# A change to a kernel

A Trainium2 kernel in raw Bass. Each change is traced through the code before it is run; then its result is given, and at the end why.

## The inputs

From the reference program:

~~~python
kernel_name = 'mk_gnn_ffn_d4_gnn_r32_24a8f5'
~~~

The reference program's inputs, by name, type and shape:

~~~text
x: float32 [3125, 256]
src: int32 [50000]
dst: int32 [50000]
edge_attr_64: float32 [50000, 64]
L0_gnn_W_fc: float32 [256, 256]
L0_gnn_W_e: float32 [64, 256]
L0_gnn_attn_h: float32 [8, 32]
L0_gnn_attn_e: float32 [8, 32]
L0_gnn_attn_t: float32 [8, 32]
L0_gnn_bias: float32 [8, 32]
L0_ffn_Wr: float32 [256, 8]
L0_ffn_br: float32 [8]
L0_ffn_W1: float32 [8, 256, 256]
L0_ffn_b1: float32 [8, 256]
L0_ffn_g1: float32 [8, 256]
L0_ffn_be1: float32 [8, 256]
L0_ffn_m1: float32 [8, 256]
L0_ffn_v1: float32 [8, 256]
L0_ffn_W2: float32 [8, 256, 256]
L0_ffn_b2: float32 [8, 256]
L0_ffn_g2: float32 [8, 256]
L0_ffn_be2: float32 [8, 256]
L0_ffn_m2: float32 [8, 256]
L0_ffn_v2: float32 [8, 256]
L0_ffn_Wo: float32 [8, 256, 256]
L0_ffn_bo: float32 [8, 256]
L1_gnn_Wq: float32 [256, 256]
L1_gnn_bq: float32 [256]
L1_gnn_Wk: float32 [256, 256]
L1_gnn_bk: float32 [256]
L1_gnn_Wv: float32 [256, 256]
L1_gnn_bv: float32 [256]
L1_gnn_Ws: float32 [256, 256]
L1_gnn_bs: float32 [256]
L1_gnn_Wl: float32 [3, 256, 256]
L1_gnn_bl: float32 [3, 256]
L1_gnn_Wr: float32 [3, 256, 256]
L1_gnn_gamma: float32 [3, 256]
L1_gnn_beta: float32 [3, 256]
L1_gnn_alpha_res: float32 []
L1_ffn_Wg: float32 [256, 8]
L1_ffn_bg: float32 [8]
L1_ffn_bias: float32 [8]
L1_ffn_W1: float32 [8, 256, 512]
L1_ffn_b1: float32 [8, 512]
L1_ffn_W2: float32 [8, 512, 256]
L1_ffn_b2: float32 [8, 256]
L2_gnn_W: float32 [256, 256]
L2_gnn_att_src: float32 [4, 64]
L2_gnn_att_dst: float32 [4, 64]
L2_gnn_bias: float32 [256]
L2_ffn_router_w: float32 [8, 256]
L2_ffn_w1: float32 [8, 256, 256]
L2_ffn_b1: float32 [8, 256]
L2_ffn_w2: float32 [8, 256, 256]
L2_ffn_b2: float32 [8, 256]
L3_gnn_W_in: float32 [256, 256]
L3_gnn_b_in: float32 [256]
L3_gnn_W_u0: float32 [320, 256]
L3_gnn_b_u0: float32 [256]
L3_gnn_W_u1: float32 [320, 256]
L3_gnn_b_u1: float32 [256]
L3_gnn_W_ro: float32 [256, 256]
L3_gnn_b_ro: float32 [256]
L3_ffn_W_fx: float32 [256, 512]
L3_ffn_b_fx: float32 [512]
L3_ffn_W_x: float32 [256, 512]
L3_ffn_b_x: float32 [512]
L3_ffn_W_slice: float32 [64, 64]
L3_ffn_b_slice: float32 [64]
L3_ffn_W_q: float32 [64, 64]
L3_ffn_W_k: float32 [64, 64]
L3_ffn_W_v: float32 [64, 64]
L3_ffn_W_out: float32 [512, 256]
L3_ffn_b_out: float32 [256]
L3_ffn_temperature: float32 [1, 8, 1, 1]
~~~

## The kernel

This version passes the check below. Parts that the changes do not touch are left out, as marked.

~~~python
from contextlib import ExitStack
import numpy as np
import concourse.bass as bass
from concourse import mybir
ALU = mybir.AluOpType
ACT = mybir.ActivationFunctionType
F32 = mybir.dt.float32
F32R = mybir.dt.float32r
BF16 = mybir.dt.bfloat16
I32 = mybir.dt.int32
U32 = mybir.dt.uint32
AX_X = mybir.AxisListType.X
ds = bass.ds
P = 128
N = 3125
NT = -(-N // P)
NP_ = NT * P
E = 50000
D = 256
KD = D // P
EA = 64
STEPS = 416
GROUPS = 4
SPG = STEPS // GROUPS
SLOTS = STEPS * P
ROWS = -(-E // P) + 1
EP = ROWS * P
RG = ROWS // 4
ER, EC = 125, E // 125
BIG = 1.0e30
NE = 8
CH = 5
TOK = CH * P
assert STEPS >= ROWS - 1 + NT - 1 and NT % CH == 0
AC = 272
W = 16
# ... lines 37 to 43 stand in the diff
LOOPS = STEPS // W
GP = Q * P
assert ROWS % 4 == 0 and EP <= SLOTS
assert EC % BK == 0 and (NT + 1) * CB + P * BK < 1 << 24
assert ES >= (2 * NP_ + NE * (P - 1)) // P and ES % 3 == 0
assert STEPS % W == 0 and W == 4 * Q
class Order:
    def __init__(self, eng, sem, start=0):
        self.eng, self.sem, self.at = eng, sem, start
    def then(self, ins):
        ins.then_inc(self.sem, 1)
        self.at = self.at + 1
        return ins
    def wait(self):
        self.eng.wait_ge(self.sem, self.at)
    def link(self, ins):
        self.then(ins)
        self.wait()
class Phase:
    def __init__(self, nc):
        self.nc, self.ctx, self.sems = nc, ExitStack(), []
    def __enter__(self):
        return self
    def sem(self, name):
        s = self.nc.alloc_semaphore(name + "_" + str(self.nc.next_id()))
        self.sems.append(s)
        return s
    def sb(self, name, shape, dt):
        return self.ctx.enter_context(self.nc.sbuf_tensor(name + "_" + str(self.nc.next_id()), shape, dt))
    def ps(self, name, shape, dt=F32):
        return self.ctx.enter_context(self.nc.psum_tensor(name + "_" + str(self.nc.next_id()), shape, dt))
# ... lines 75 to 81 left out
def edge_steps(nc, g):
    with Phase(nc) as ph:
        sb, ps, sem = ph.sb, ph.ps, ph.sem
# ... lines 85 to 88 left out
        ones = sb("ones", [P, P], F32)
# ... lines 90 to 93 left out
        rows = sb("rows", [P, 2, NT], F32)
# ... lines 95 to 110 left out
        loaded, consts, counted, summed, done, own, stored, gown = (
            sem(x) for x in ("loaded", "consts", "counted", "summed", "done", "own", "stored", "gown"))
        with nc.Block() as block:
# ... lines 114 to 127 left out
            def _(pool):
                o = Order(pool, gown)
                o.then(nc.gpsimd.memset(ones[:], 1.0))
# ... lines 131 to 141 left out
            def _(dve):
# ... lines 143 to 158 left out
                o.link(v.tensor_copy(rows[:], rows_i[:]))
                o.link(v.scalar_tensor_tensor(span[:], rows[:, 1, :], 1.0, rows[:, 0, :], ALU.add, ALU.subtract))
                o.link(v.scalar_tensor_tensor(nst[:], inside[:], 0.0, span[:], ALU.is_gt, ALU.mult))
                o.link(v.tensor_tensor_scan(cum[:], ones[:, 0:NT], nst[:], 0.0, ALU.mult, ALU.add))
                o.link(v.tensor_sub(first[:], cum[:], nst[:]))
                o.link(v.tensor_sub(base[:, 1:NT + 1], rows[:, 0, :], first[:]))
# ... lines 165 to 176 left out
            def _(pe):
                pe.wait_ge(counted, 1)
                nc.tensor.matmul(cnt_ps[:], ones[0:ER, :], cnt[:], start=True, stop=True).then_inc(summed, 1)
def slot_tables(nc, g):
    with Phase(nc) as ph:
        sb, ps, sem = ph.sb, ph.ps, ph.sem
# ... lines 183 to 200 left out
        with nc.Block() as block:
# ... lines 202 to 208 left out
            def _(sp):
                sp.dma_start(row_i[:], g.row_dram.partition_broadcast(P)).then_inc(row_in, 16)
                sp.wait_ge(tabbed, 2)
                sp.wait_ge(fr, 1)
                sp.dma_start(g.loc_slots.rearrange("(g p l) -> p g l", g=GROUPS, l=P), loc_h[:]).then_inc(loc_out, 16)
                sp.dma_start(g.slo_slots.rearrange("(g p l) -> p g l", g=GROUPS, l=P), slo_h[:]).then_inc(loc_out, 16)
# ... lines 215 to 228 left out
            def _(dve):
# ... lines 230 to 242 left out
                for q in range(GROUPS):
                    o.then(v.tensor_scalar(loc[:, q, :], dst[:, q, :], g.node0_b[:, q:q + 1], None, ALU.subtract))
# ... lines 245 to 281 left out
def pair_places(nc, g):
    with Phase(nc) as ph:
        sb, sem = ph.sb, ph.sem
# ... lines 285 to 289 left out
        with nc.Block() as block:
# ... lines 291 to 307 left out
            def _(dve):
# ... lines 309 to 326 left out
                o.link(v.tensor_scalar(part[:], row[:], g.pidx[0:ER, :], None, ALU.subtract))
# ... lines 328 to 352 left out
def node_rows(nc, g, srcs, w_drams, cols, bias, sinks, ln=False, xn=None, xt=None, relu_add=None, heads=None, puts=(0, 0), early=()):
# ... lines 354 to 357 left out
    by_act = bias is None
    with Phase(nc) as ph:
        sb, ps, sem = ph.sb, ph.ps, ph.sem
        w = sb("w", [P, S, KD, max(cols, 8)], F32)
        brow = sb("brow", [P, max(cols, 8)], F32)
        rows = sb("rows", [P, 2 * CH, D], F32) if ln and xn is None else None
# ... lines 364 to 371 left out
        w_in, own, rows_set, var_set, std_set, turned, taken, multiplied, summed, evacuated, stored = (sem(x) for x in (
            "w_in", "own", "rows_set", "var_set", "std_set", "turned", "taken", "multiplied", "summed", "evacuated", "stored"))
# ... lines 374 to 378 left out
        loads = 16 * (len(w_drams) + (1 if bias is not None else 0))
        stores = [(res, table) for _, _, res, table in sinks if table is not None]
        def normal(n):
            if xn is not None:
                return xn[:, n, :]
            return rows[:, n % (2 * CH), :]
# ... lines 385 to 388 left out
        with nc.Block() as block:
# ... lines 390 to 394 left out
            def _(sp):
                for wd, s_, c0 in w_drams:
                    sp.dma_start(w[:, s_, :, c0:c0 + wd.shape[1]], by_partition(wd)).then_inc(w_in, 16)
                for q, att in enumerate(per_head):
                    sp.dma_start(head_rows[q][:], att.partition_broadcast(P)).then_inc(head_in, 16)
                if bias is not None:
                    sp.dma_start(brow[:, 0:cols], bias.partition_broadcast(P)).then_inc(w_in, 16)
                for to, of, landed in early:
                    sp.dma_start(to, of).then_inc(landed, 16)
                for i in range(NT // CH if stores else 0):
                    sp.wait_ge(evacuated, i * CH + CH)
                    for res, table in stores:
                        sp.dma_start(tile_rows(table[i * TOK:(i + 1) * TOK, :]), res[:, i * CH:(i + 1) * CH, :]).then_inc(stored, 16)
# ... lines 408 to 412 left out
            def _(dve):
                v = nc.vector
                o = Order(dve, own)
                def spread(i):
# ... lines 417 to 424 left out
                def center(i):
# ... lines 426 to 430 left out
                    for j in range(CH):
                        n = i * CH + j
                        v.tensor_scalar(normal(n), srcs[0][:, n, :], mv[:, b, j, 0:1], rstd[:, b, j:j + 1],
                                        ALU.subtract, ALU.mult).then_inc(rows_set, 1)
# ... lines 435 to 534 left out
def loaded(nc, engine, row, at, n, top):
    _, values = nc.values_load_multi_w_load_instructions(
        row[0:1, ds(at, n)], engines=(engine,), min_val=0, max_val=top,
        skip_runtime_bounds_check_because="the step tables are clamped to this range where they are made")
    return values
class Ring:
    def __init__(self, nc, ph, g, name, width):
        self.nc, self.g = nc, g
        self.rows = ph.sb(f"{name}_rows", [P, W, width], F32)
        self.got = [ph.sem(f"{name}_got{b}") for b in range(Q)]
    def program(self, pool, table, used, at, kept=None):
        for n in range(STEPS // Q):
# ... lines 547 to 550 left out
            for j in range(Q):
                self.nc.gpsimd.indirect_dma_start(
                    out=self.rows[:, (n % Q) * Q + j, :], out_offset=None, in_=table,
                    in_offset=bass.IndirectOffsetOnAxis(ap=self.g.src_a[:, n * Q + j:n * Q + j + 1], axis=0)
                ).then_inc(self.got[n % Q], 16)
def edge_sum(nc, g, table, acc, extra, heads=0):
    X = extra.shape[2] if extra is not None else 0
    C = D + X
    with Phase(nc) as ph:
        sb, ps, sem = ph.sb, ph.ps, ph.sem
# ... lines 561 to 563 left out
        far = sb("far", [P, 2, Q, P], F32) if X else None
        msg = sb("msg", [P, 2, Q, C], F32) if X else None
        ps_a = ps("ps_a", [P, 8, 512])
        zeroed, sel_set, extra_set, msg_set, summed, added, far_set = (sem(x) for x in (
            "zeroed", "sel_set", "extra_set", "msg_set", "summed", "added", "far_set"))
        share = 16 if table is None else 64
        with nc.Block() as block:
            @block.gpsimd
            def _(pool):
                if table is not None:
                    ring.program(pool, table, summed, lambda n: n * Q + Q + 8)
                for n in range(STEPS // Q if table is None else 0):
# ... lines 576 to 578 left out
                    nc.gpsimd.tensor_tensor(
                        msg[:, b % 2, :, 0:D].rearrange("p j (h d) -> p j h d", h=heads),
                        ring.rows[:, b * Q:(b + 1) * Q, :].rearrange("p j (h d) -> p j h d", h=heads),
# ... lines 582 to 584 left out
            def _(sp):
                for n in range(STEPS // Q if table is None else 0):
# ... lines 587 to 589 left out
                    sp.dma_start(ring.rows[:, b * Q:(b + 1) * Q, :].rearrange("p j d -> p (j d)"), g.slot_rows[n]
                                 ).then_inc(ring.got[b], 16)
            @block.vector
            def _(dve):
# ... lines 594 to 598 left out
                def prepare(i, b):
                    at = ds(i * W + b * Q, Q)
                    v.tensor_tensor(sel[:, b % 2, :, :], g.lane[:].unsqueeze(1).broadcast_to([P, Q, P]),
                                    g.loc_a[:, at].unsqueeze(2).broadcast_to([P, Q, P]), ALU.is_equal).then_inc(sel_set, 1)
                def add(i, b):
                    tiles = loaded(nc, mybir.EngineType.DVE, g.tile_row, i * W + b * Q, Q, NT - 1)
                    for j in range(Q):
# ... lines 606 to 608 left out
                        to = (odd if j % 2 else acc)[:, ds(tiles[j], 1), 0:C].rearrange("p a c -> p (a c)")
                        v.tensor_tensor(to, to, ps_a[:, n % 8, 0:C], ALU.add).then_inc(added, 1)
# ... lines 611 to 626 left out
            def _(act):
                def measure(n):
                    if n >= 2:
                        act.wait_ge(sel_set, n - 1)
                    for j in range(Q):
                        ins = nc.scalar.activation(far[:, n % 2, j, :], g.lane[:], ACT.Abs, scale=-1.0,
                                                   bias=g.loc_a[:, n * Q + j:n * Q + j + 1])
                    ins.then_inc(far_set, 1)
                if X:
                    measure(0)
                    for n in range(STEPS // Q):
# ... lines 638 to 641 left out
                        act.wait_ge(far_set, n + 1)
                        nc.scalar.activation(sel[:, n % 2, :, :], far[:, n % 2, :, :], ACT.Relu, scale=-1.0, bias=1.0).then_inc(sel_set, 1)
            @block.tensor
            def _(pe):
                pe.sem_inc(summed, 8)
                with nc.tensor.Fori(0, LOOPS) as i:
                    for b in range(Q):
                        pe.wait_ge(sel_set, i * Q + b + 1)
# ... lines 650 to 654 left out
                        for j in range(Q):
                            n = b * Q + j
                            rhs = msg[:, b % 2, j, :] if X else ring.rows[:, n, :]
                            pe.wait_ge(added, i * W + n + 1)
                            nc.tensor.matmul(ps_a[:, n % 8, 0:C], sel[:, b % 2, j, :], rhs, start=True, stop=True).then_inc(summed, 1)
def edge_logits(nc, g, table, width, node_cols, logits, value0, key0, second=None, attr_w=None, dot_scale=None, pairs=False):
    C = node_cols.shape[2]
    H = logits.shape[2]
    with Phase(nc) as ph:
        sb, ps, sem = ph.sb, ph.ps, ph.sem
        ring = Ring(nc, ph, g, "logit", width)
        locs = sb("locs", [P, Q, GP], BF16)
        sel_t = sb("sel_t", [P, 2, Q, P], F32)
# ... lines 668 to 670 left out
        ps_b = ps("ps_b", [P, 2, 2 if C > P else 1, 512])
        locs_in = [sem(f"locs_in{b}") for b in range(Q)]
        att_in = [sem(f"att_in{b}") for b in range(Q)] if attr_w is not None else None
        kept = [sem(f"kept{b}") for b in range(Q)]
        sel_set, made, read, own, merged, dumped = (sem(x) for x in ("sel_set", "made", "read", "own", "merged", "dumped"))
# ... lines 676 to 679 left out
        def product(b, j):
            if C > P:
                return ps_b[:, b % 2, j // 2, (j % 2) * 256:(j % 2) * 256 + C]
            return ps_b[:, b % 2, 0, j * P:j * P + C]
        with nc.Block() as block:
            @block.gpsimd
            def _(pool):
# ... lines 687 to 689 left out
                ring.program(pool, table, read, lambda n: n + 3, kept)
            @block.sync
            def _(sp):
                with nc.sync.Fori(0, LOOPS) as i:
                    for b in range(Q):
                        sp.wait_ge(sel_set, i * Q + b + 1)
                        sp.dma_start(locs[:, b, :], g.loc_slots[ds(i * (W * P) + b * GP, GP)].partition_broadcast(P)
                                     ).then_inc(locs_in[b], 16)
                        if attr_w is not None:
                            rows = loaded(nc, mybir.EngineType.SP, g.row_row, i * W + b * Q, Q, ROWS - 1)
                            sp.wait_ge(made, i * Q + b + 1)
                            for j in range(Q):
                                sp.dma_start(att[:, b * Q + j, :], g.ins["attr_t"][ds(rows[j], 1), :, :].rearrange("a e l -> (a e) l")
                                             ).then_inc(att_in[b], 16)
            @block.scalar
            def _(act):
                for n in range(STEPS // Q):
                    b = n % Q
                    act.wait_ge(ring.got[b], (n // Q) * 64 + 64)
                    act.dma_start(g.slot_rows[n].rearrange("p (j d) -> p j d", d=D),
                                  ring.rows[:, b * Q:(b + 1) * Q, value0:value0 + D]).then_inc(kept[b], 16)
# ... lines 711 to 719 left out
            def _(dve):
                v = nc.vector
                dve.sem_inc(sel_set, 4)
                dve.sem_inc(read, 2)
                o = Order(dve, merged)
                def select(n):
                    b = n % Q
                    dve.wait_ge(locs_in[b], (n // Q) * 16 + 16)
                    v.tensor_scalar(sel_t[:, b % 2, :, :].rearrange("p j e -> p (j e)"), locs[:, b, :],
                                    g.pidx[:], None, ALU.is_equal).then_inc(sel_set, 1)
                def combine(n):
# ... lines 731 to 734 left out
                    if dot_scale:
                        for j in range(Q):
                            ins = v.tensor_tensor_reduce(prod[:, j, :], ring.rows[:, b * Q + j, key0:key0 + D], product(b, j),
# ... lines 738 to 740 left out
                        v.tensor_copy(at, total[:, b % 2, :, :]).then_inc(read, 1)
                    else:
                        both = ps_b[:, b % 2, 0, :].rearrange("p (j c) -> p j c", c=P)
                        v.tensor_tensor(total[:, b % 2, :, :], ring.rows[:, b * Q:(b + 1) * Q, key0:key0 + H],
# ... lines 745 to 748 left out
                        v.scalar_tensor_tensor(at, total[:, b % 2, :, :], 0.2, total[:, b % 2, :, :], ALU.mult, ALU.max
                                               ).then_inc(read, 1)
# ... lines 751 to 791 left out
            def _(pe):
                pe.sem_inc(made, 4)
                with nc.tensor.Fori(0, LOOPS) as i:
                    for b in range(Q):
                        tiles = loaded(nc, mybir.EngineType.PE, g.tile_row, i * W + b * Q, Q, NT - 1)
                        pe.wait_ge(sel_set, i * Q + b + 5)
                        pe.wait_ge(read, i * Q + b + 1)
                        if attr_w is not None:
                            pe.wait_ge(att_in[b], i * 64 + 64)
                        for j in range(Q):
                            ins = nc.tensor.matmul(product(b, j), sel_t[:, b % 2, j, :],
                                                   node_cols[:, ds(tiles[j], 1), :].rearrange("p a c -> p (a c)"),
                                                   start=True, stop=attr_w is None)
                            if attr_w is not None:
                                ins = nc.tensor.matmul(product(b, j), att[:, b * Q + j, :], attr_w, start=False, stop=True)
                        ins.then_inc(made, 1)
class Late:
    def __init__(self, nc, ph, g):
        self.nc, self.g = nc, g
        self.rows = ph.sb("late_rows", [P, W, D], F32)
        self.got = [ph.sem(f"late_got{b}") for b in range(Q)]
        self.kept = [ph.sem(f"late_kept{b}") for b in range(Q)]
    def gather(self, pool, n):
        b = n % Q
        if n >= Q:
            pool.wait_ge(self.kept[b], 16 * (n // Q))
        for j in range(Q):
            self.nc.gpsimd.indirect_dma_start(
                out=self.rows[:, b * Q + j, :], out_offset=None, in_=self.g.tab,
                in_offset=bass.IndirectOffsetOnAxis(ap=self.g.src_a[:, n * Q + j:n * Q + j + 1], axis=0)
            ).then_inc(self.got[b], 16)
    def store(self, sp, n):
        b = n % Q
        sp.wait_ge(self.got[b], 64 * (n // Q) + 64)
        sp.dma_start(self.g.slot_rows[n], self.rows[:, b * Q:(b + 1) * Q, :].rearrange("p j d -> p (j d)")).then_inc(self.kept[b], 16)
def table_logits(nc, g, late, gathers, a_s, node_cols, logits, second):
    H = logits.shape[2]
# ... lines 829 to 846 stand in the diff
                nc.gpsimd.iota(lane[:], [[1, NT], [0, H]], 0, 0, allow_small_or_imprecise_dtypes=True).then_inc(laned, 1)
                for n in range(gathers):
                    late.gather(pool, n)
            @block.sync
            def _(sp):
                kept = 0
# ... lines 853 to 863 stand in the diff
                while kept < gathers - 1:
                    late.store(sp, kept)
                    kept += 1
# ... lines 867 to 879 stand in the diff
                        measure(n + 1)
                    act.wait_ge(far_set, n + 1)
                    if n >= 2:
                        act.wait_ge(made, n - 1)
# ... lines 884 to 890 stand in the diff
                    pe.wait_ge(from_set, n + 1)
                    if n >= 2:
# ... lines 893 to 911 stand in the diff
                    if n >= 2:
                        dve.wait_ge(parted, n - 1)
                    for j in range(Q):
                        ins = v.scalar_tensor_tensor(picked[:, n % 2, j, :, :].rearrange("p t h -> p (t h)"), lane[:].rearrange("p t h -> p (t h)"),
                                                     hi[:, n * Q + j:n * Q + j + 1], ps_a[:, n % 2, j * NT * H:(j + 1) * NT * H],
                                                     ALU.is_equal, ALU.mult)
                    ins.then_inc(chosen, 1)
                def gather_up(n):
                    dve.wait_ge(chosen, n + 1)
                    if n >= 2:
                        dve.wait_ge(summed, n - 1)
                    v.tensor_reduce(part[:, n % 2, :, :], picked[:, n % 2, :, :, :].rearrange("p j t h -> p j h t"), AX_X, ALU.add
                                    ).then_inc(parted, 1)
                def add(n):
                    both = ps_b[:, n % 2, :].rearrange("p (j c) -> p j c", c=P)
                    v.tensor_copy(second[:, n * Q:n * Q + Q, :], both[:, :, H:2 * H])
                    dve.wait_ge(parted, n + 1)
                    if n >= 2:
                        dve.wait_ge(read, n - 1)
                    v.tensor_tensor(total[:, n % 2, :, :], part[:, n % 2, :, :], both[:, :, 0:H], ALU.add).then_inc(summed, 1)
                def leak(n):
# ... lines 933 to 943 stand in the diff
                    if n + 1 < SG:
                        select(n + 1)
                    choose(n)
                    if n:
                        leak(n - 1)
                    gather_up(n)
                    add(n)
                leak(SG - 1)
def late_sum(nc, g, late, have, acc, extra, heads):
# ... lines 953 to 959 stand in the diff
        at[by_pool[n]] += 1
        place.append(at[by_pool[n]])
    with Phase(nc) as ph:
        sb, ps, sem = ph.sb, ph.ps, ph.sem
        rows = sb("sum_rows", [P, W, D], F32)
        odd = sb("odd", [P, NT, C], F32)
        sel, far = (sb(n, [P, 2, Q, P], F32) for n in ("sel", "far"))
        msg = sb("msg", [P, 2, Q, C], F32)
        ps_a = ps("ps_a", [P, 8, 512])
        rows_in = [sem(f"rows_in{b}") for b in range(Q)]
        zeroed, sel_set, extra_set, msg_v, msg_p, summed, added, far_set = (sem(x) for x in (
            "zeroed", "sel_set", "extra_set", "msg_v", "msg_p", "summed", "added", "far_set"))
        def product(eng, n):
            b = n % Q
            return eng.tensor_tensor(
                msg[:, n % 2, :, 0:D].rearrange("p j (h d) -> p j h d", h=heads),
                rows[:, b * Q:(b + 1) * Q, :].rearrange("p j (h d) -> p j h d", h=heads),
                extra[:, n * Q:n * Q + Q, 0:heads].unsqueeze(3).broadcast_to([P, Q, heads, D // heads]), ALU.mult)
        with nc.Block() as block:
            @block.gpsimd
            def _(pool):
                done = have
                for n in range(SG):
                    if n == FIRST - 1:
                        for done in range(have, min(have + AHEAD, SG)):
                            late.gather(pool, done)
                        done = min(have + AHEAD, SG)
                    if by_pool[n]:
                        if done < SG:
                            late.gather(pool, done)
                            done += 1
                        pool.wait_ge(rows_in[n % Q], 16 * (n // Q) + 16)
# ... lines 992 to 995 left out
            def _(sp):
                kept = have - 1
                for n in range(SG):
                    while kept < SG and kept < (have - 1 + AHEAD * n // FIRST if n < FIRST else have + AHEAD - 1 + (n - FIRST) // 3):
# ... lines 1000 to 1007 left out
                    sp.dma_start(rows[:, (n % Q) * Q:(n % Q + 1) * Q, :].rearrange("p j d -> p (j d)"), g.slot_rows[n]).then_inc(rows_in[n % Q], 16)
            @block.scalar
            def _(act):
                def measure(n):
                    if n >= 2:
                        act.wait_ge(sel_set, n - 1)
                    for j in range(Q):
                        ins = nc.scalar.activation(far[:, n % 2, j, :], g.lane[:], ACT.Abs, scale=-1.0,
                                                   bias=g.loc_a[:, n * Q + j:n * Q + j + 1])
                    ins.then_inc(far_set, 1)
                measure(0)
                for n in range(SG):
                    if n + 1 < SG:
# ... lines 1021 to 1024 left out
                    act.wait_ge(far_set, n + 1)
                    nc.scalar.activation(sel[:, n % 2, :, :], far[:, n % 2, :, :], ACT.Relu, scale=-1.0, bias=1.0).then_inc(sel_set, 1)
            @block.tensor
            def _(pe):
                for n in range(SG):
                    pe.wait_ge(sel_set, n + 1)
# ... lines 1031 to 1035 left out
                    for j in range(Q):
# ... lines 1037 to 1039 left out
                        nc.tensor.matmul(ps_a[:, s % 8, 0:C], sel[:, n % 2, j, :], msg[:, n % 2, j, :], start=True, stop=True).then_inc(summed, 1)
            @block.vector
            def _(dve):
                v = nc.vector
                def multiply(n):
                    if not by_pool[n]:
                        dve.wait_ge(rows_in[n % Q], 16 * (n // Q) + 16)
# ... lines 1047 to 1049 left out
                def add(n):
                    tiles = loaded(nc, mybir.EngineType.DVE, g.tile_row, n * Q, Q, NT - 1)
                    for j in range(Q):
# ... lines 1053 to 1056 left out
                        to = (odd if j % 2 else acc)[:, ds(tiles[j], 1), 0:C].rearrange("p a c -> p (a c)")
                        v.tensor_tensor(to, to, ps_a[:, s % 8, 0:C], ALU.add).then_inc(added, 1)
# ... lines 1059 to 1062 left out
                for n in range(SG):
                    if n + 1 < SG:
# ... lines 1065 to 1068 left out
def segment_max(nc, g, logits, maxima, H, puts=(0, 0), late=None, gathers=(0, 0)):
# ... lines 1070 to 1073 left out
    with Phase(nc) as ph:
        sb, ps, sem = ph.sb, ph.ps, ph.sem
# ... lines 1076 to 1087 left out
        ps_s = ps("ps_s", [P, 512])
        cut_in, own, laid, turned, kept, ended, lined, carried, begun, topped, back, taken = (sem(x) for x in (
            "cut_in", "own", "laid", "turned", "kept", "ended", "lined", "carried", "begun", "topped", "back", "taken"))
        with nc.Block() as block:
# ... lines 1092 to 1101 left out
            def _(sp):
                for c in range(C):
                    at = g.cut_slots[c * S:c * S + S + 1]
                    sp.dma_start(cut[c * H:(c + 1) * H, :], at.partition_broadcast(H)).then_inc(cut_in, 16)
# ... lines 1106 to 1110 left out
            def _(pe):
# ... lines 1112 to 1125 left out
                for n in range(2):
                    ins = t.transpose(ps_s[0:CH_, n:n + 1], given[:, n, :, :].rearrange("a c h -> a (c h)"), g.ident[0:1, 0:1])
# ... lines 1128 to 1152 left out
            def _(dve):
# ... lines 1154 to 1175 left out
                o.link(v.tensor_copy(start[:], ps_s[0:CH_, 0:2]))
                o.link(v.tensor_tensor_scan(fwd[:], cut[:, 0:S], lt[:], start[:, 0:1], ALU.add, ALU.max))
                v.tensor_tensor_scan(bwd[:, ::-1], cut[:, S:0:-1], fwd[:, ::-1], start[:, 1:2], ALU.add, ALU.max).then_inc(topped, 1)
def mean_layers(nc, g, h, hr, rdeg, w, rows):
# ... lines 1180 to 1182 left out
    with Phase(nc) as ph:
        sb, ps, sem = ph.sb, ph.ps, ph.sem
# ... lines 1185 to 1191 left out
        ps_a = ps("ps_a", [P, 2, 512])
# ... lines 1193 to 1195 left out
        based, used, summed, sel_set, whole, halved, combined, rectified, turned, taken, made, split, spread, final = (sem(x) for x in (
            "based", "used", "summed", "sel_set", "whole", "halved", "combined", "rectified", "turned", "taken", "made", "split", "spread", "final"))
        both = lambda a: a.rearrange("p s d -> p (s d)")
        with nc.Block() as block:
# ... lines 1200 to 1214 left out
            def _(pe):
# ... lines 1216 to 1223 left out
                def project(p):
                    pe.wait_ge(taken, p + 1)
                    if p >= 2:
                        pe.wait_ge(spread, p - 1)
# ... lines 1228 to 1230 left out
                for l in range(L):
# ... lines 1232 to 1237 left out
                    for i in range(T):
# ... lines 1239 to 1241 left out
                        for n in range(NT):
                            k = q * CH + n // CH
                            if i == 0:
                                pe.wait_ge(spread, NT * l + n + 1)
                            if n % CH == 0:
                                pe.wait_ge(blocks_in[k % RC], 16 * (k // RC) + 16)
                            ins = nc.tensor.matmul(ps_a[:, q % 2, :], blocks[:, k % RC, n % CH, :], both(side[:, n, :, :]),
# ... lines 1249 to 1255 left out
                        else:
                            pe.wait_ge(sel_set, l * NT + i)
                            pe.wait_ge(combined, l * T + 1)
                            nc.tensor.matmul(ps_a[:, q % 2, :], sel[:, i % 2, :], both(shared[:]), start=False, stop=True
# ... lines 1260 to 1274 left out
            def _(dve):
                v = nc.vector
                def evacuate(p):
# ... lines 1278 to 1280 left out
                    v.tensor_tensor(hr[:, t, :], ps_o[:, p % 2, D:2 * D], rows[:, p // NT, :], ALU.add)
                    dve.wait_ge(split, p + 1)
                    v.tensor_tensor(side[:, t, 1, :], ps_o[:, p % 2, 0:D], side[:, t, 0, :].bitcast(F32), ALU.subtract).then_inc(spread, 1)
                def choose(l, t):
                    if l or t >= 2:
                        dve.wait_ge(summed, l * T + t if t >= 2 else l * T)
                    v.tensor_scalar(sel[:, (t + 1) % 2, :], g.lane[:], behind[:, t:t + 1], None, ALU.is_equal).then_inc(sel_set, 1)
                def add_halves(l):
                    q = l * T
                    dve.wait_ge(summed, q + 1)
                    v.tensor_copy(new[:, 0, :], ps_a[:, q % 2, 0:D]).then_inc(whole, 1)
                    dve.wait_ge(whole, 2 * l + 1)
                    v.tensor_tensor(new[:, 1, :], new[:, 0, :], ps_a[:, q % 2, D:2 * D], ALU.add).then_inc(whole, 1)
# ... lines 1294 to 1296 left out
                    v.tensor_tensor(shared[:, 1, :], new[:, 1, :], shared[:, 0, :].bitcast(F32), ALU.subtract).then_inc(combined, 1)
# ... lines 1298 to 1351 left out
def experts(nc, g, xt, hidden, w_last, b_last, wts, ws, w_in):
# ... lines 1353 to 1366 left out
    with Phase(nc) as ph:
        sb, ps, sem = ph.sb, ph.ps, ph.sem
# ... lines 1369 to 1374 left out
        b_in, made, shaped, made_y, added, stored, wc_in, based = (sem(x) for x in (
            "b_in", "made", "shaped", "made_y", "added", "stored", "wc_in", "based"))
        with nc.Block() as block:
# ... lines 1378 to 1420 left out
            def _(act):
                with nc.scalar.Fori(0, NT // CH) as i:
                    for n, (e, l, m, h) in enumerate(inner):
# ... lines 1424 to 1427 left out
                        nc.scalar.activation(hid[l][:, e % 2, m, h * HF:(h + 1) * HF], ps_h[:, n % 4, 0:HF], func,
                                             bias=biases[:, e, m:m + 1],
                                             scale=scales[:, e, m:m + 1] if scales is not None else 1.0).then_inc(shaped, 1)
            @block.vector
            def _(dve):
                v = nc.vector
                dve.wait_ge(b_in, 16)
                with nc.vector.Fori(0, NT // CH) as i:
                    dve.wait_ge(added, i * NO)
                    v.tensor_copy(wc[:], wts[:, ds(i * CH, CH), :]).then_inc(wc_in, 1)
# ... lines 1438 to 1469 left out
def gnn0(nc, g):
    with Phase(nc) as ph:
        sb = ph.sb
# ... lines 1473 to 1492 left out
        bias = sb("bias", [P, D], F32)
# ... lines 1494 to 1513 left out
        sb = ph.sb
# ... lines 1515 to 1537 left out
def top2(nc, g, w, oh, oh2, w0, w1, bias_rows=()):
    with Phase(nc) as ph:
        sb = ph.sb
        iota = sb("iota", [P, NE], F32)
        eq, rest = (sb(n, [P, NT, NE], F32) for n in ("eq", "rest"))
        m1, idx = (sb(n, [P, NT], F32) for n in ("m1", "idx"))
        rows = [sb(f"row{n}", [P, NE], F32) for n in range(len(bias_rows))]
# ... lines 1545 to 1566 left out
def assign_slots(nc, g, oh, oh2, slot, eid):
    with Phase(nc) as ph:
        sb, ps, sem = ph.sb, ph.ps, ph.sem
        before, ones = sb("before", [P, P], F32), sb("ones", [P, P], F32)
# ... lines 1571 to 1579 left out
        own, chosen, counted = sem("own"), sem("chosen"), sem("counted")
        flat = lambda a: a.rearrange("p a b -> p (a b)")
        with nc.Block() as block:
            @block.vector
            def _(dve):
# ... lines 1585 to 1589 left out
                dve.sem_inc(chosen, 1)
# ... lines 1591 to 1613 left out
            def _(pe):
                pe.wait_ge(chosen, 1)
# ... lines 1616 to 1618 left out
def routed_experts(nc, g, xn, w_first, func, b1, w_last, b_last, slot, eid, w0, w1, skip=False):
    F = w_first.shape[2]
    M = F // P
    R = 3
    with Phase(nc) as ph:
        sb, ps, sem = ph.sb, ph.ps, ph.sem
# ... lines 1625 to 1639 left out
        w_in, placed, turned, taken, made, shaped, made_y, added, mixed = (sem(x) for x in (
            "w_in", "placed", "turned", "taken", "made", "shaped", "made_y", "added", "mixed"))
# ... lines 1642 to 1644 left out
        with nc.Block() as block:
# ... lines 1646 to 1665 left out
            def _(sp):
                for e in range(NE):
                    sp.dma_start(wl[:, e, :, :], by_partition(w_last[e])).then_inc(w_in, 16)
                for e in range(NE):
                    sp.dma_start(b_out[:, e, :], b_last[e].partition_broadcast(P)).then_inc(w_in, 16)
# ... lines 1671 to 1673 left out
                def load(i, j):
                    sp.dma_start(xs[:, j, :], g.moe_x[ds((i * R + j) * P, P), :]).then_inc(xs_in[j], 16)
                def load_first(j, e):
                    sp.dma_start(wf[:, j, :, :], w_first[ds(e, 1), :, :].rearrange("a (k p) c -> p (a k) c", p=P)).then_inc(wf_in[j], 16)
# ... lines 1678 to 1733 left out
            def _(act):
# ... lines 1735 to 1742 left out
                def shape(i, j, e):
# ... lines 1744 to 1746 left out
                    for m in range(M):
                        ins = a.activation(hid[:, j, m, :], ps_h[:, j, m * P:(m + 1) * P], func,
                                           bias=b1[0][:, ds(e, 1), m:m + 1].rearrange("p a c -> p (a c)"))
# ... lines 1750 to 1792 left out
        sb = ph.sb
# ... lines 1794 to 1848 left out
        sb = ph.sb
# ... lines 1850 to 1859 left out
def gnn2(nc, g):
    with Phase(nc) as ph:
        sb = ph.sb
        hw = sb("hw", [P, NT, D], F32)
        cols = sb("cols", [P, NT, 8], F32)
        a_s = sb("a_s", [P, NT, 4], F32)
        extra = sb("extra", [P, STEPS, 9], F32)
        late = Late(nc, ph, g)
        adst, loop, rows = cols[:, :, 0:4], cols[:, :, 4:8], hw[:]
# ... lines 1869 to 1886 left out
        late_sum(nc, g, late, LATE[1], acc, extra, heads=4)
        bias = sb("bias", [P, D], F32)
# ... lines 1889 to 1911 left out
        sb = ph.sb
# ... lines 1913 to 1922 left out
def edge_max(nc, g, table, w_dram, hv):
    with Phase(nc) as ph:
        sb, ps, sem = ph.sb, ph.ps, ph.sem
        rows = sb("max_rows", [P, W, D], F32)
# ... lines 1927 to 1934 left out
        ps_b = ps("ps_b", [P, 2, 512])
# ... lines 1936 to 1939 left out
        w_in, zeroed, made, mixed, turned, ran, returned, taken = (sem(x) for x in (
            "w_in", "zeroed", "made", "mixed", "turned", "ran", "returned", "taken"))
        with nc.Block() as block:
# ... lines 1943 to 1954 left out
            def _(sp):
                sp.dma_start(w[:], w_dram).then_inc(w_in, 16)
                for n in range(RG):
# ... lines 1958 to 1964 left out
                    sp.dma_start(same[:, b, :], g.same_rows[n * GP:(n + 1) * GP].partition_broadcast(P)).then_inc(same_in[b], 16)
# ... lines 1966 to 2009 left out
            def _(act):
                for n in range(RG):
# ... lines 2012 to 2014 left out
                    for k in range(2):
                        act.wait_ge(returned, 2 * n + k + 1)
                        s = b * Q + 2 * k
                        nc.scalar.activation(back[:, s:s + 2, :].rearrange("p j d -> p (j d)"), ps_b[:, k, :], ACT.Copy).then_inc(taken, 1)
# ... lines 2019 to 2056 left out
        sb, sem = ph.sb, ph.sem
# ... lines 2058 to 2075 left out
        sb = ph.sb
# ... lines 2077 to 2083 left out
def ffn3(nc, g):
    H, G, C = 8, 64, 64
    M = H // 2
    with Phase(nc) as ph:
        sb = ph.sb
# ... lines 2089 to 2098 left out
def slice_weights(nc, g, ph, wt, tok, H, G, C, M):
    sb = ph.sb
# ... lines 2101 to 2106 left out
    with Phase(nc) as p2:
        sb, ps, sem = p2.sb, p2.ps, p2.sem
# ... lines 2109 to 2114 left out
        ps_b = ps("ps_b", [P, 512])
        clear, w_in, wx_in, small_in, turned, taken, spread, made, own, placed = (sem(x) for x in (
            "clear", "w_in", "wx_in", "small_in", "turned", "taken", "spread", "made", "own", "placed"))
        with nc.Block() as block:
# ... lines 2119 to 2134 left out
            def _(pe):
# ... lines 2136 to 2141 left out
                pe.wait_ge(spread, 1)
# ... lines 2143 to 2156 left out
            def _(dve):
# ... lines 2158 to 2160 left out
                v.tensor_copy(bx_bc[:], bx[:].unsqueeze(2).broadcast_to([P, M, P])).then_inc(spread, 1)
# ... lines 2162 to 2174 left out
    with Phase(nc) as p2:
        sb, ps, sem = p2.sb, p2.ps, p2.sem
# ... lines 2177 to 2180 left out
        ps_l, ps_s = ps("ps_l", [P, 2, 512]), ps("ps_s", [P, M, 512])
        ps_f, ps_t = ps("ps_f", [P, 512]), ps("ps_t", [P, 512])
        ones, lmade, added, peaked, zset, eset, fmade, fset, wset, tmade, ttaken, smade, summed, turned_over, ended = (
            sem(x) for x in ("ones", "lmade", "added", "peaked", "zset", "eset", "fmade", "fset", "wset", "tmade", "ttaken",
                             "smade", "summed", "turned_over", "ended"))
        flat = lambda a: a.rearrange("p h n -> p (h n)")
        with nc.Block() as block:
# ... lines 2188 to 2219 left out
            def _(act):
# ... lines 2221 to 2229 left out
                act.wait_ge(ones, 1)
# ... lines 2231 to 2240 left out
            def _(dve):
                v = nc.vector
                def add(t):
# ... lines 2244 to 2246 left out
                    v.tensor_tensor(flat(z[:, t % 3, :, :]), ps_l[:, t % 2, :], bz[:], ALU.add).then_inc(added, 1)
# ... lines 2248 to 2250 left out
                def shift(t):
                    dve.wait_ge(peaked, t + 1)
                    zb = z[:, t % 3, :, :]
                    v.tensor_tensor(zb, zb, top[:, t % 3, :].unsqueeze(2).broadcast_to([P, H, G]), ALU.subtract).then_inc(zset, 1)
# ... lines 2255 to 2271 left out
                v.memset(fx[:], 1.0).then_inc(ones, 1)
# ... lines 2273 to 2288 left out
                for m in range(M):
                    v.tensor_copy(tok[:, m, :], ps_s[:, m, 0:P + 1]).then_inc(ended, 1)
# ... lines 2291 to 2294 left out
def slice_attention(nc, g, ph, tok, mix, H, G, C, M):
    sb, ps, sem = ph.sb, ph.ps, ph.sem
# ... lines 2297 to 2308 left out
    bias = sb("bias", [P, D], F32)
    w_in, own, pe_own, b_in = sem("w_in"), sem("own"), sem("pe_own"), sem("b_in")
    flat = lambda a: a.rearrange("p h g -> p (h g)")
    with nc.Block() as block:
# ... lines 2313 to 2317 left out
        def _(sp):
            sp.dma_start(bias[:], row_bc(g.ins["L3_ffn_b_out"])).then_inc(b_in, 16)
# ... lines 2320 to 2396 left out
    ps, sem = ph.ps, ph.sem
    ps_o = ps("ps_o", [P, 8, 512])
    made, added, stored = (sem(x) for x in ("made", "added", "stored"))
# ... lines 2400 to 2420 left out
def build(nc, ins, out, first=0, last=8):
    g = Net()
    g.ins, g.out = ins, out
# ... lines 2424 to 2426 left out
        def sb(name, shape, dt=F32):
            return ctx.enter_context(nc.sbuf_tensor(name, shape, dt))
# ... lines 2429 to 2431 left out
        g.loc_slots = dram("loc_slots", [SLOTS], BF16)
        g.slo_slots = dram("slo_slots", [SLOTS], BF16)
# ... lines 2434 to 2510 left out
    ins = {k[3:]: nc.dram_tensor(k, a.shape, mybir.dt.from_np(a.dtype), kind="ExternalInput").ap()
           for k, a in arrays.items()}
# ... lines 2513 to 2516 left out
~~~

## The check

Each version is built for the chip and then run in the instruction-level simulator with its race detector on. The run must end, and the outputs must be finite and agree with the reference within bounds. A version can fail by a data race, a semaphore race, a deadlock, NaN or inf, wrong values, a read of memory that it has not written, or a refusal by the build. The simulator fills memory that was never written with NaN and refuses most reads of bytes that still belong to an earlier tile.

## Change 1, to the kernel above

~~~diff
--- before.py
+++ after.py
@@ -37,7 +37,7 @@
 Q = 4
 ES = 57
 BK = 40
-LATE = (66, 75)
+LATE = (55, 64)
 PUT0, PUT1, PUT2 = 24, 54, 360
 CN = NT * P
 CB = P * CN
@@ -829,18 +829,21 @@
     SG = STEPS // Q
     with Phase(nc) as ph:
         sb, ps, sem = ph.sb, ph.ps, ph.sem
-        locs, slos = sb("locs", [P, Q, GP], BF16), sb("slos", [P, Q, GP], BF16)
-        sel_t, far, from_t = (sb(n, [P, 2, Q, P], F32) for n in ("sel_t", "far", "from_t"))
+        rows = sb("rows", [1, Q, 2, GP], BF16)
+        ones = sb("ones", [1, P], BF16)
+        sel_t, far, from_t = (sb(n, [P, 2, Q, P], BF16) for n in ("sel_t", "far", "from_t"))
+        table = sb("table", [P, 3, NT, H], BF16)
+        columns = sb("columns", [P, NT, 3, 2 * H], BF16)
+        left, rest = sb("left", [P, 2, NT, H], F32), sb("rest", [P, 2, NT, 2 * H], F32)
         hi_i, hi = sb("hi_i", [P, STEPS], I32), sb("hi", [P, STEPS], F32)
         lane = sb("lane", [P, NT, H], F32)
         minus = sb("minus", [P, 1], F32)
         picked = sb("picked", [P, 2, Q, NT, H], F32)
         part, total = (sb(n, [P, 2, Q, H], F32) for n in ("part", "total"))
-        ps_a, ps_b = ps("ps_a", [P, 2, 512]), ps("ps_b", [P, 2, 512])
-        locs_in = [sem(f"locs_in{b}") for b in range(Q)]
-        slos_in = [sem(f"slos_in{b}") for b in range(Q)]
-        ready, laned, sel_set, far_set, from_set, made, chosen, parted, copied, summed, read = (sem(x) for x in (
-            "ready", "laned", "sel_set", "far_set", "from_set", "made", "chosen", "parted", "copied", "summed", "read"))
+        ps_a, ps_b, ps_l, ps_s = (ps(n, [P, 2, 512]) for n in ("ps_a", "ps_b", "ps_l", "ps_s"))
+        rows_in = [sem(f"rows_in{b}") for b in range(Q)]
+        ready, laned, thirds, sel_set, far_set, from_set, made, chosen, parted, copied, summed, read, spread = (sem(x) for x in (
+            "ready", "laned", "thirds", "sel_set", "far_set", "from_set", "made", "chosen", "parted", "copied", "summed", "read", "spread"))
         with nc.Block() as block:
             @block.gpsimd
             def _(pool):
@@ -853,11 +856,9 @@
                 for n in range(SG):
                     b = n % Q
                     if n >= Q:
-                        sp.wait_ge(sel_set, n - Q + 1)
-                    sp.dma_start(locs[:, b, :], g.loc_slots[n * GP:(n + 1) * GP].partition_broadcast(P)).then_inc(locs_in[b], 16)
-                    if n >= Q:
-                        sp.wait_ge(far_set, n - Q + 1)
-                    sp.dma_start(slos[:, b, :], g.slo_slots[n * GP:(n + 1) * GP].partition_broadcast(P)).then_inc(slos_in[b], 16)
+                        sp.wait_ge(spread, n - Q + 1)
+                    sp.dma_start(rows[:, b, 0, :], g.loc_slots[n * GP:(n + 1) * GP].rearrange("(a n) -> a n", a=1)).then_inc(rows_in[b], 16)
+                    sp.dma_start(rows[:, b, 1, :], g.slo_slots[n * GP:(n + 1) * GP].rearrange("(a n) -> a n", a=1)).then_inc(rows_in[b], 16)
                     while kept < min(gathers - 1, (n - 6) * gathers // SG):
                         late.store(sp, kept)
                         kept += 1
@@ -867,13 +868,12 @@
             @block.scalar
             def _(act):
                 def measure(n):
-                    b = n % Q
-                    act.wait_ge(slos_in[b], 16 * (n // Q) + 16)
+                    act.wait_ge(spread, n + 1)
                     if n >= 2:
                         act.wait_ge(from_set, n - 1)
-                    nc.scalar.activation(far[:, n % 2, :, :].rearrange("p j e -> p (j e)"), slos[:, b, :], ACT.Abs, bias=minus[:]
+                    nc.scalar.activation(far[:, n % 2, :, :].rearrange("p j e -> p (j e)"), ps_s[:, n % 2, :], ACT.Abs, bias=minus[:]
                                          ).then_inc(far_set, 1)
-                act.wait_ge(ready, 1)
+                act.wait_ge(ready, 2)
                 measure(0)
                 for n in range(SG):
                     if n + 1 < SG:
@@ -884,7 +884,18 @@
                     nc.scalar.activation(from_t[:, n % 2, :, :], far[:, n % 2, :, :], ACT.Relu, scale=-1.0, bias=1.0).then_inc(from_set, 1)
             @block.tensor
             def _(pe):
-                table = a_s.rearrange("p t h -> p (t h)")
+                def broadcast(n):
+                    b = n % Q
+                    pe.wait_ge(rows_in[b], 32 * (n // Q) + 32)
+                    if n >= 2:
+                        pe.wait_ge(sel_set, n - 1)
+                        pe.wait_ge(far_set, n - 1)
+                    nc.tensor.matmul(ps_l[:, n % 2, :], ones[:], rows[:, b, 0, :], start=True, stop=True)
+                    nc.tensor.matmul(ps_s[:, n % 2, :], ones[:], rows[:, b, 1, :], start=True, stop=True).then_inc(spread, 1)
+                pe.wait_ge(ready, 1)
+                broadcast(0)
+                broadcast(1)
+                pe.wait_ge(thirds, 10)
                 for n in range(SG):
                     tiles = loaded(nc, mybir.EngineType.PE, g.tile_row, n * Q, Q, NT - 1)
                     pe.wait_ge(sel_set, n + 1)
@@ -893,19 +904,24 @@
                         pe.wait_ge(chosen, n - 1)
                         pe.wait_ge(summed, n - 1)
                     for j in range(Q):
-                        nc.tensor.matmul(ps_a[:, n % 2, j * NT * H:(j + 1) * NT * H], from_t[:, n % 2, j, :], table, start=True, stop=True)
-                        ins = nc.tensor.matmul(ps_b[:, n % 2, j * P:j * P + 2 * H], sel_t[:, n % 2, j, :],
-                                               node_cols[:, ds(tiles[j], 1), :].rearrange("p a c -> p (a c)"), start=True, stop=True)
+                        for c in range(3):
+                            nc.tensor.matmul(ps_a[:, n % 2, j * NT * H:(j + 1) * NT * H], from_t[:, n % 2, j, :],
+                                             table[:, c, :, :].rearrange("p t h -> p (t h)"), start=c == 0, stop=c == 2)
+                        for c in range(3):
+                            ins = nc.tensor.matmul(ps_b[:, n % 2, j * P:j * P + 2 * H], sel_t[:, n % 2, j, :],
+                                                   columns[:, ds(tiles[j], 1), c, :].rearrange("p a c -> p (a c)"),
+                                                   start=c == 0, stop=c == 2)
                     ins.then_inc(made, 1)
+                    if n + 2 < SG:
+                        broadcast(n + 2)
             @block.vector
             def _(dve):
                 v = nc.vector
                 def select(n):
-                    b = n % Q
-                    dve.wait_ge(locs_in[b], 16 * (n // Q) + 16)
+                    dve.wait_ge(spread, n + 1)
                     if n >= 2:
                         dve.wait_ge(made, n - 1)
-                    v.tensor_scalar(sel_t[:, n % 2, :, :].rearrange("p j e -> p (j e)"), locs[:, b, :],
+                    v.tensor_scalar(sel_t[:, n % 2, :, :].rearrange("p j e -> p (j e)"), ps_l[:, n % 2, :],
                                     g.pidx[:], None, ALU.is_equal).then_inc(sel_set, 1)
                 def choose(n):
                     dve.wait_ge(made, n + 1)
@@ -933,11 +949,26 @@
                     dve.wait_ge(summed, n + 1)
                     v.scalar_tensor_tensor(logits[:, n * Q:n * Q + Q, :], total[:, n % 2, :, :], 0.2, total[:, n % 2, :, :], ALU.mult, ALU.max
                                            ).then_inc(read, 1)
+                v.memset(ones[:], 1.0).then_inc(ready, 1)
                 v.tensor_scalar(minus[:], g.pidx[:], -1.0, None, ALU.mult).then_inc(ready, 1)
                 v.tensor_scalar(hi_i[:], g.src_a[:], 7, None, ALU.arith_shift_right).then_inc(ready, 1)
-                dve.wait_ge(ready, 2)
+                dve.wait_ge(ready, 3)
                 v.tensor_copy(hi[:], hi_i[:]).then_inc(ready, 1)
-                dve.wait_ge(ready, 3)
+                v.tensor_copy(table[:, 0, :, :], a_s).then_inc(thirds, 1)
+                v.tensor_copy(columns[:, :, 0, :], node_cols[:]).then_inc(thirds, 1)
+                dve.wait_ge(thirds, 2)
+                v.tensor_tensor(left[:, 0, :, :], a_s, table[:, 0, :, :], ALU.subtract).then_inc(thirds, 1)
+                v.tensor_tensor(rest[:, 0, :, :], node_cols[:], columns[:, :, 0, :], ALU.subtract).then_inc(thirds, 1)
+                dve.wait_ge(thirds, 4)
+                v.tensor_copy(table[:, 1, :, :], left[:, 0, :, :]).then_inc(thirds, 1)
+                v.tensor_copy(columns[:, :, 1, :], rest[:, 0, :, :]).then_inc(thirds, 1)
+                dve.wait_ge(thirds, 6)
+                v.tensor_tensor(left[:, 1, :, :], left[:, 0, :, :], table[:, 1, :, :], ALU.subtract).then_inc(thirds, 1)
+                v.tensor_tensor(rest[:, 1, :, :], rest[:, 0, :, :], columns[:, :, 1, :], ALU.subtract).then_inc(thirds, 1)
+                dve.wait_ge(thirds, 8)
+                v.tensor_copy(table[:, 2, :, :], left[:, 1, :, :]).then_inc(thirds, 1)
+                v.tensor_copy(columns[:, :, 2, :], rest[:, 1, :, :]).then_inc(thirds, 1)
+                dve.wait_ge(ready, 4)
                 dve.wait_ge(laned, 1)
                 select(0)
                 for n in range(SG):
@@ -953,7 +984,7 @@
     X = extra.shape[2]
     C = D + X
     SG = STEPS // Q
-    FIRST, AHEAD = 24, 12
+    FIRST, AHEAD = 24, 14
     by_pool = [n >= FIRST and n % 3 == 2 for n in range(SG)]
     place, at = [], [0, 0]
     for n in range(SG):
~~~

### Trace

1. Hunks in order.
 - `LATE` goes from (66, 75) to (55, 64): the gather counts that `gnn2` hands out, `LATE[1]` being `have` in `late_sum`.
 - `table_logits` buffers: `locs`, `slos` go; `rows` [1,4,2,512] BF16, `ones`, `table`, `columns`, `left`, `rest` come; `sel_t`, `far`, `from_t` become BF16; PSUM gains `ps_l`, `ps_s`; semaphores `rows_in`, `thirds`, `spread` come, `locs_in`, `slos_in` go.
 - SP loads one row per table instead of a partition broadcast.
 - ACT reads `ps_s`; its `ready` wait is 2.
 - PE gains `broadcast(n)` and triple matmuls.
 - DVE reads `ps_l`, and builds three BF16 pieces of each table.
 - `late_sum`: `AHEAD` goes from 12 to 14.

2. Space. PSUM: four tensors of [P, 2, 512] F32 are 4 × 4096 = 16384 B, exactly 8 banks. `edge_sum` and `late_sum` also take all 8 banks in their phases, and the printed `gnn2` lines hold no PSUM. SBUF: removed 8192 for the two tables and 6144 by the BF16 narrowing; added 8192 + 256 + 600 + 1200 + 800 + 1600 = 12648. The net is 1688 B less, before padding. It fits.

3. Operands. `broadcast` multiplies `ones` [1,128] by `rows[:, b, 0, :]` [1,512], both BF16 on partition 0, into 512 fp32 columns, one bank. The Trainium skill's PSUM page limits one output to one bank, and this is one. ACT reads one PSUM tensor; DVE reads `ps_l` with the `g.pidx[:]` scalar. Both engines may read PSUM. `columns[:, ds(tiles[j], 1), c, :]` has a size-1 dim of step 24 before 8 contiguous elements; the first piece's destination is [P,25,8] against `node_cols` with 8 columns. The output is 8 wide, as before. Can the size-1 dim be merged? `b1[0][:, ds(e, 1), m:m + 1].rearrange("p a c -> p (a c)")` merges a size-1 dim whose step is M, so that form already builds.

4. Values. Lane numbers 0 to 127 and their differences are exact in BF16; 1 − |d| clipped is 0 or 1. Multiplying a row by 1.0 in fp32 returns it. `table` pieces: round, subtract, round, subtract, round, so three 8-bit pieces cover a 24-bit mantissa and the three products add in fp32. Does a later `start` damage an earlier sum? For each j the three `ps_a` matmuls finish before the `ps_b` ones and before j+1; the next `start` clears bits, not data, of a closed group. The sums stand.

5. Set-up counts. `ready`: memset 1, `minus` 2, `hi_i` 3, `hi` 4, all from DVE. PE waits 1 for `ones`, ACT waits 2 for `minus`, DVE waits 3 before reading `hi_i` and 4 before the loop. `thirds`: increments in pairs, 2, 4, 6, 8, 10; DVE waits 2, 4, 6, 8 between dependent pairs and PE waits 10. Each piece is written before it is read.

6. Row loads. Two DMAs add 32 to `rows_in[b]` per trip, and `broadcast(n)` waits `32 * (n // Q) + 32`: n=0 wants 32, n=4 wants 64, n=103 wants 832. Could a partial count from the next trip satisfy it? SP waits `spread, n - Q + 1` before refilling slot b, so n=4 starts after `broadcast(0)` completed. No mixing, and the old row is already read.

7. PSUM reuse. `broadcast(2)` writes bank 0 of `ps_l` and `ps_s` after `sel_set` 1 and `far_set` 1, which are select(0) and measure(0). `spread` sits on the second matmul; the TensorE page of the Trainium skill says matmuls complete in program order, so it covers the first also.

8. Liveness of `table_logits`. PE does broadcasts 0 and 1, then step 0 needs select(0) and from_t(0); both need `spread` 1 only. At step n=50 PE ends with `broadcast(52)`, needing `sel_set` 51 and `far_set` 51, already demanded by that step's matmuls. DVE's select(52) waits `spread` 53 and `made` 51, both from PE step 50, which needs choose(48) and add(48). The last broadcast is 103, after step 101. No cycle.

9. `Late` in `table_logits`: with 55 gathers, the stores reach index 53 at the end, and pool's gather(54) needs store 50. The call site and the hand-over in `segment_max` are left out; `late_sum` begins with `kept = have - 1` = 63, which assumes stores 0..62 and gathers 0..63 done.

10. Gathers in `late_sum`, with SG = 104 and have = 64. At pool step 23, gathers 64..77 are issued and `done` = 78. `by_pool` steps are 26, 29, ..., 101, which is 26 steps, one gather each: 78..103. So every gather is issued, the last at step 101. This is an exact fit; formerly 75 + 12 = 87 left 17 gathers for 26 steps.

11. Stores in `late_sum`. SP's bound for n ≥ 24 is `have + AHEAD - 1 + (n - FIRST) // 3` = 77 + (n − 24)//3, and `kept` stays below it. n=24: bound 77, stores through 76. n=60: bound 89, through 88. n=101: 77//3 = 25, bound 102, through 101. n=102: 78//3 = 26, bound 103, through 102. n=103: 79//3 = 26, bound still 103, so stores still end at 102. Store 103 would need (n − 24)//3 ≥ 27, that is n ≥ 105, beyond the loop. The old bound 86 + (n − 24)//3 reached 104 at n = 78, so every store was issued long before.

12. Question: is slot row 103 stored anywhere else? After the load line the printed text goes straight to `@block.scalar`, so nothing follows the SP loop. The only other room in SP's section is in the left-out lines 1000 to 1007, which hold the `while` body and whatever waits precede the load. `late.store` is the method that fills `g.slot_rows[n]` here. At n=103 the load from `g.slot_rows[103]` needs store 103. A load guarded by the natural wait on `late.kept[3]`, 16 × 26 = 416, would see only 25 stores, 400 (103 is the 26th of slot 3), and never pass; SP stops. Then `rows_in[3]` stays at 400, `multiply(103)` on DVE waits for 416 for ever, and PE and `add` stop behind it. Those lines being unseen, an unguarded load would instead read stale DRAM.

13. Earlier trips of the same loop: store 78+i is issued at SP n = 30+3i, its gather at pool step 26+3i, after row 23+3i was loaded; gather 78+i needs store 74+i, issued by SP n = 18+3i. Those are live, so the block runs until its last trip.

14. Weighing. The `table_logits` rewrite closes on all counted points. The fault is the store bound in `late_sum`, one short: 103 against the needed 104, on every schedule. With the row load waiting on its store, the forecast is a hang on SP at n = 103, most likely found as a deadlock. Wrong data or a race is the weaker alternative if the unseen lines do not wait.

Verdict before the run: it deadlocks (chance of passing: 9 in 100).

### Result

The version deadlocked.

~~~text
DeadlockException: Deadlock detected!
simulate(): machine quiescent with 5 timeline(s) still parked — deadlock:
  The program has branches, so an instruction said to be still to come may never run.
  Core 0: SP is stuck at I-42525 (DMACopy, kernel.py:1039): late_kept3_24956 (Sem109) is 400 and must be >= 416. Everything found on this core that adds to it has run; SP I-42486 (DMACopy, kernel.py:826) is the last in program order.
  Core 0: ACT is stuck at I-49521 (EventSemaphore, just after kernel.py:1057): barrier_Pool_Activation_PE_DVE_SP_release (Sem97) is 0 and must be >= 1. PL I-49530 (EventSemaphore, just before kernel.py:78) would add 4, but comes 1 instruction after I-49529, where PL is stuck; 43 more instructions would add to it.
  Core 0: PL is stuck at I-49529 (EventSemaphore, just before kernel.py:78): barrier_Pool_Activation_PE_DVE_SP_gather (Sem96) is 1 and must be >= 4. ACT I-49533 (Drain) would add 1, but comes 1 instruction after I-49521, where ACT is stuck; 174 more instructions would add to it.
  Core 0: PE is stuck at I-44590 (EventSemaphore, just before kernel.py:1071): msg_v_41530 (Sem117) is 77 and must be >= 78. DVE I-49422 (TensorTensor, kernel.py:1005) would add 1, but comes 1 instruction after I-49421, where DVE is stuck.
  Core 0: DVE is stuck at I-49421 (EventSemaphore, just before kernel.py:1005): rows_in3_41526 (Sem113) is 400 and must be >= 416. SP I-42525 (DMACopy, kernel.py:1039) would add 16, but SP is stuck at it.
~~~

## Trying a fix

Steps 11 and 12 found this: SP's late_kept3 at 400 of 416 is the missing store 103, and DVE's rows_in3 and PE's msg_v wait behind it. The store bound must reach 104 by n = 103; AHEAD sets it together with the gathers, so 15 moves both.

~~~diff
--- before.py
+++ after.py
@@ -985,5 +985,5 @@
     C = D + X
     SG = STEPS // Q
-    FIRST, AHEAD = 24, 14
+    FIRST, AHEAD = 24, 15
     by_pool = [n >= FIRST and n % 3 == 2 for n in range(SG)]
     place, at = [], [0, 0]
~~~

The bound becomes 78 + (n - 24) // 3, which is 104 at n = 102, so store 103 precedes the last load. Pool gathers 64..78 first, then 79..103 in steps 26 to 98. Gather 78 needs store 74, which SP issues at n = 20 without Pool's products. Store 79+i at n = 30+3i keeps its old distance from its gather. No space changes. The risk left is a wrong value or race that the deadlock hid. Chance of passing: 90 in 100.

The patched version passed the check.

The run confirms that the patched version ends with right values and no race found; it was not run on a chip. The patch cures the fault by issuing the missing store; the only wait that comes with it is the one on `self.got[b]` inside `late.store`. It gives up one line of the change, `AHEAD` 14, and the exact fit of gathers: the last Pool step, 101, now issues none.

## Why change 1 failed

The rule comes from the code's arithmetic: at the last trip the store bound is `have` + `AHEAD` − 1 + 26, and it must reach 104, so `have` + `AHEAD` must be at least 79. The passing kernel had 75 + 12 = 87, a margin of 8; the change left 78, one short. A chip would hang too (not run), since no instruction issues the missing increment.

The trace in hindsight. The forecast was right, and by the true cause, in steps 11 and 12.

Step 13 is false in "store 74+i, issued by SP n = 18+3i": below n = 24 the bound is 63 + 14n//24, so store 74 comes at n = 21 and store 75 at n = 23. Its "after row 23+3i was loaded" is also false for i = 0, because step 23 is not in `by_pool` and has no such wait. Neither alters the finding. Step 8's "both need `spread` 1 only" is false for `from_t(0)`: ACT calls `measure(1)`, which waits for `spread` 2, before it. PE runs `broadcast(1)` before step 0, so this makes no cycle.

Step 12 rested on the left-out wait before the load; the message settles it. Step 9 left the hand-over in `segment_max` unseen; the patched version passed with it as it stands.

To carry over. When a hand-over count or look-ahead of a loop that issues stores by a bound such as `have + AHEAD - 1 + (n - FIRST) // 3` changes, evaluate the bound at the last trip and check that it reaches the total, separately from the gather count.
